# A change to a kernel

A Trainium2 kernel in raw Bass. Each change is traced through the code before it is run; then its result is given, and at the end why.

## The inputs

The reference program's inputs, by name, type and shape:

~~~text
L0_attn_x: float32 [2, 1024, 128]
L0_attn_ln_w: float32 [128]
L0_attn_ln_b: float32 [128]
L0_attn_qkv_w: float32 [384, 128]
L0_attn_qkv_b: float32 [384]
L0_attn_out_w: float32 [128, 128]
L0_attn_out_b: float32 [128]
L0_ffn_gate_w: float32 [128, 64]
L0_ffn_gate_b: float32 [64]
L0_ffn_w1: float32 [64, 128, 512]
L0_ffn_b1: float32 [64, 512]
L0_ffn_w2: float32 [64, 512, 128]
L0_ffn_b2: float32 [64, 128]
L1_attn_W_rvk: float32 [384, 128]
L1_attn_W_out: float32 [128, 128]
L1_attn_time_decay: float32 [128]
L1_attn_time_first: float32 [128]
L1_ffn_Wg: float32 [128, 8]
L1_ffn_W1: float32 [8, 128, 256]
L1_ffn_b1: float32 [8, 256]
L1_ffn_W2: float32 [8, 256, 128]
L1_ffn_b2: float32 [8, 128]
~~~

## The kernel

This version passes the check below. Parts that the changes do not touch are left out, as marked.

~~~python
from contextlib import ExitStack
import concourse.bass as bass
from concourse import mybir
ALU = mybir.AluOpType
ACT = mybir.ActivationFunctionType
AX = mybir.AxisListType.X
F32 = mybir.dt.float32
F16 = mybir.dt.float16
BF16 = mybir.dt.bfloat16
U32 = mybir.dt.uint32
I32 = mybir.dt.int32
P = 128
D = 128
# ... lines 14 to 16 left out
def build(nc, x_d, ln_w_d, ln_b_d, qkv_w_d, qkv_b_d, out_w_d, out_b_d, gate_w_d, gate_b_d, w1_d, b1_d, w2_d, b2_d,
          rvk_w_d, rout_w_d, decay_d, first_d, wg_d, mw1_d, mb1_d, mw2_d, mb2_d, out_d):
    B, N, _ = x_d.shape
    T = B * N
    NT = T // P
    CH = 4
    NC = NT // CH
    BLK = CH * P
# ... lines 25 to 30 left out
    E0, TOPK, CAP, H0 = w1_d.shape[0], 3, 64, w1_d.shape[2]
    SLOTS = E0 * CAP
    NPAIR = E0 // 2
# ... lines 34 to 36 left out
    SCALE = float(HD) ** 0.5
    RING = 4
    ROUNDS = NPAIR // RING
    EARLY = N // BLK
# ... lines 41 to 44 left out
    MOE_END = MOE_FROM + ROUND_TILES * ROUNDS
    def moe_step(n):
        return divmod(n - MOE_FROM, ROUND_TILES) if MOE_FROM <= n < MOE_END else (None, None)
    DOWN = {MOE_FROM + ROUND_TILES * (G + 1) + 2: G for G in range(ROUNDS)}
# ... lines 49 to 52 left out
    TOKENS = {tokens_tile(g): g for g in range(1, NG)}
    def tokens_issued(n):
        return sum(1 for at in TOKENS if at < n)
    def downs_issued(n):
        return sum(1 for at in DOWN if at + 1 < n)
    LATE = (9, 17, 22, 25, 27, 29, 30)
    MIXED = (94, 109, 111, 112, 120, 125)
    PAIRED = LATE + MIXED + tuple(range(MOE_FROM, MOE_END)) + (MOE_END + 2, MOE_END + 3)
# ... lines 61 to 67 stand in the diff
        def sem(name):
            return ctx.enter_context(nc.semaphore(name))
        RA = sb("region_a", [P, 11776])
        RB = sb("region_b", [P, 20480])
        def carve(region, at, words, dt=F32):
            v = region[:, at:at + words]
            return v if dt == F32 else v.bitcast(dt)
        X = carve(RA, 0, 2048).rearrange("p (t d) -> p t d", d=D)
        QKA = carve(RA, 2048, 4096).rearrange("p (s t d) -> p s t d", s=2, d=D)
        KS = carve(RA, 6144, 1024, F16).rearrange("p (n w d) -> p n w d", w=4, d=HD)
        QS = carve(RA, 7168, 1024, F16).rearrange("p (n w d) -> p n w d", w=4, d=HD)
        LG = carve(RA, 8192, 1024).rearrange("p (t e) -> p t e", e=E0)
# ... lines 80 to 86 stand in the diff
        b1_rows = carve(RA, 2048, 512)[0:E0].rearrange("e (m c) -> e c m", c=HC0)
        b1_cols = carve(RA, RW * 3 + 2048, HC0 * E0).rearrange("p (c e) -> p c e", e=E0)
        ring_b2 = carve(RA, 0, RW * RING).rearrange("p (i w) -> p i w", i=RING)[:, :, 2560:2688]
        ring_in = [carve(RA, RW * i + 2688, 128) for i in range(RING)]
        MW1 = carve(RA, 0, 2048).rearrange("p (e h) -> p e h", e=E1)
        MW2 = carve(RA, 2048, 2048).rearrange("p (e c d) -> p e c d", e=E1, d=D)
        KT = carve(RB, 0, 4096, F16).rearrange("p (g n) -> p g n", g=NHG)
        QT = carve(RB, 4096, 4096, F16).rearrange("p (g n) -> p g n", g=NHG)
        VA = carve(RB, 8192, 4096).rearrange("p (t h w) -> p t h w", h=HEADS, w=VW)
        PR = carve(RB, 12288, 8192).rearrange("p (a j n) -> p a j n", a=PBUF, j=HG)
        HN = carve(RB, 12288, 2048).rearrange("p (t d) -> p t d", d=D)
        XNT = carve(RB, 14336, 1024).rearrange("p (a n) -> p a n", a=2)
        HT = carve(RB, 15360, 1024).rearrange("p (a n) -> p a n", a=2)
        TMPs = [TMP, carve(RB, 16384, 1024)]
        KSs = [KS, carve(RB, 17408, 1024, F16).rearrange("p (n w d) -> p n w d", w=4, d=HD)]
        QSs = [QS, carve(RB, 18432, 1024, F16).rearrange("p (n w d) -> p n w d", w=4, d=HD)]
        WL1 = carve(RB, 19456, 512).rearrange("p (j n) -> p j n", n=P)
        HS = carve(RB, 14336, 2048).rearrange("p (a c n) -> p a c n", a=2, c=HC1)
        wkv = [carve(RA, 4096 + 512 * i, 512) for i in range(14)]
        KX, VX, ER, D1, D2, PM, F1, F2, EV, NU, DE, T1, RWa, RWb = wkv
        RWT = [RWa, RWb]
        BASE = sb("base", [P, NT, D])
        XN = sb("xn", [P, NT, D])
        ident = sb("ident", [P, P])
        ident16 = sb("ident16", [P, P], F16)
        before = sb("before", [P, P], BF16)
        ones = sb("ones", [P, P], BF16)
        iota_e = sb("iota_e", [P, E0])
# ... lines 115 to 119 left out
        qkv_b = sb("qkv_b", [P, 3 * D])
        gate_w = sb("gate_w", [P, 2, E0])
        gate_b = sb("gate_b", [P, E0])
        out_b = sb("out_b", [P, D])
        WG = sb("wg", [P, E1])
        MB2 = sb("mb2", [E1, D])
# ... lines 126 to 132 left out
        NB = sb("shift2", [P, NT])
        EPS = sb("eps", [P, 1])
        NQ = sb("norm2", [P, 128])
        NS = sb("norm", [P, 128])
        MX = sb("top", [P, NT, 8])
        IX = sb("top_i", [P, NT, 8], U32)
        IXF = sb("top_if", [P, NT, TOPK])
        GE = sb("gates", [P, NT, TOPK])
# ... lines 141 to 150 stand in the diff
        OTs = sb("av_out", [P, 2, BLK])
        STG = sb("x1_rows", [P, 2560])
        HB = sb("h_rows", [P, RING, H0])
        MIO = sb("slots_io", [P, 2 * RING * P])
        BT = MIO[:, 0:RING * P]
        HTS = XN[:].rearrange("p (i t) d -> p i (t d)", i=RING)
        Y = MIO[:, RING * P:2 * RING * P].rearrange("p (i d) -> p i d", d=D)
        y_even, y_odd = XN[:].rearrange("p t d -> p (t d)")[:, 0:CH * TOPK * D], sb("y_rows", [P, CH * TOPK * D])[:]
        YGS = [r.rearrange("p (t k d) -> p t k d", k=TOPK, d=D) for r in (y_even, y_odd)]
        KSL = sb("k_split", [P, 1024])
        NL = sb("norms_late", [P, NC - EARLY, 128])
        def halves(words):
            return words.bitcast(F16).rearrange("p (n w d) -> p n w d", w=4, d=HD)
# ... lines 164 to 166 left out
        XN2 = carve(STG, 0, 512).rearrange("p (t d) -> p t d", d=D)
        XN2T = carve(STG, 512, 2048).rearrange("p (c n) -> p c n", c=NC)
        GTT = XN[:].rearrange("p t d -> p (t d)")[:, CH * TOPK * D:CH * TOPK * D + BLK]
        OTT = KSL[:, 0:BLK]
# ... lines 171 to 174 left out
        I8 = sb("i8", [P, CH, 8], U32)
# ... lines 176 to 181 left out
        PP, AA, BB = (HB[:].rearrange("p i n -> p (i n)")[:, (BLK + 1) * i:(BLK + 1) * (i + 1)] for i in range(3))
        NEGW = sb("neg_w", [P, 1])
        ps = [ctx.enter_context(nc.psum_tensor(f"bank{i}", [P, 512], F32)) if i > 3 else None for i in range(8)]
        S = ctx.enter_context(nc.psum_tensor("scores", [P, HG, 512], F32))
        for i in range(4):
            ps[i] = S[:, i]
        AV = ps[4]
        DECAY, FIRST, LNW, LNB, VB = (COL[:, 16 + i:17 + i] for i in range(5))
        names = """w_in c_in l1_in mw_in y_out const_ready xn_out base_done pool_chain dve_chain
# ... lines 191 to 197 stand in the diff
        x_in = [sem(f"x_in{c}") for c in range(NC)]
        ring_in_a = [sem(f"ring_a{i}") for i in range(RING)]
        ring_in_b = [sem(f"ring_b{i}") for i in range(RING)]
        ring_in_x = [sem(f"ring_x{i}") for i in range(RING)]
        gathered = [sem(f"gathered{c}") for c in range(NC)]
        out_done = [sem(f"out_done{i}") for i in range(2)]
        def chain(eng, name):
            count = [0]
            def link(ins):
                count[0] += 1
                ins.then_inc(s[name], 1)
                eng.wait_ge(s[name], count[0])
# ... lines 210 to 212 left out
        def _(sp):
            for c in range(NC):
                sp.dma_start(X[:, CH * c:CH * c + CH, :], x_v[:, CH * c:CH * c + CH, :]).then_inc(x_in[c], 16)
            sp.dma_start(WL[:, 3], out_w_d).then_inc(s["w_in"], 16)
            sp.dma_start(qkv_b[:], qkv_b_d.partition_broadcast(P)).then_inc(s["c_in"], 16)
            for h in range(2):
                sp.dma_start(gate_w[:, h], gate_w_d).then_inc(s["c_in"], 16)
            sp.dma_start(gate_b[:], gate_b_d.partition_broadcast(P)).then_inc(s["c_in"], 16)
            sp.dma_start(out_b[:], out_b_d.partition_broadcast(P)).then_inc(s["c_in"], 16)
            for dst, src in ((WL1[:, 0:3], rvk_w_d.rearrange("(j p) d -> p j d", p=P)), (WL1[:, 3], rout_w_d),
                             (SMALL[0:16], mb1_d.rearrange("e (c p) -> (e c) p", p=P)),
                             (SMALL[16:17], decay_d.unsqueeze(0)), (SMALL[17:18], first_d.unsqueeze(0))):
                sp.dma_start(dst, src).then_inc(s["w1_in"], 16)
# ... lines 226 to 231 stand in the diff
            def load_down(m, i):
                sp.dma_start(ring_w2[i].rearrange("p e c d -> p e (c d)"),
                             w2_d[2 * m:2 * m + 2].rearrange("e (p c) d -> p e (c d)", c=HC0)).then_inc(ring_in_b[i], 16)
            def load_shifts(G):
                for e in range(2):
                    first = 2 * RING * G + e
                    sp.dma_start(ring_b2[CAP * e:CAP * e + CAP], b2_d[first:first + 2 * RING - 1:2].partition_broadcast(CAP)
                                 ).then_inc(s["b2_in"], 16)
            sp.wait_ge(s["inverted"], 1)
            sp.wait_ge(s["base_done"], 2 * NC)
            sp.wait_ge(s["late_split"], 2 * (NC - EARLY))
            sp.dma_start(b1_rows.rearrange("e c m -> e m c"), b1_d.rearrange("e (m c) -> e m c", c=HC0)).then_inc(s["b1_in"], 16)
# ... lines 244 to 247 left out
            load_shifts(0)
            for G in range(ROUNDS):
                if G + 1 < ROUNDS:
                    for i in range(RING):
                        sp.wait_ge(s["h_sb"], RING * G + (i + 1))
                        load_up(RING * (G + 1) + i, i)
                if G:
                    sp.wait_ge(s["down_done"], G)
# ... lines 256 to 267 stand in the diff
                sp.dma_start(out_v[:, CH * c:CH * c + CH, :], BASE[:, CH * c:CH * c + CH, :]).then_inc(out_done[c % 2], 16)
            for a in range(2):
                sp.wait_ge(out_done[a], 16 * NC // 2)
        @block.gpsimd
        def _(pool):
            link = chain(pool, "pool_chain")
            g = nc.gpsimd
# ... lines 275 to 280 stand in the diff
            g.affine_select(out=ident16[:], in_=ident16[:], compare_op=ALU.not_equal, fill=1.0, base=0,
                            pattern=[[-1, P]], channel_multiplier=1)
            g.memset(ones[:], 1.0)
# ... lines 284 to 289 stand in the diff
            pool.wait_ge(s["c_in"], 80)
            def late_squares(c):
                pool.wait_ge(s["qkv_sb"], 2 * (c + 1))
                pool.wait_ge(s["nq_ready"], c % 2 + 1)
                qk = QKA[:, :, CH * c:CH * c + CH, :].rearrange("p s t d -> p s (t d)")
                g.tensor_tensor(TMPs[c % 2].rearrange("p (s n) -> p s n", s=2), qk, qk, ALU.mult).then_inc(s["late_in"], 1)
            for c in range(EARLY):
                qa = QKA[:, 0, CH * c:CH * c + CH, :].rearrange("p t (h d) -> p (t h) d", d=HD)
                pool.wait_ge(s["inv_ready"], c + 1)
                g.tensor_tensor(qa, qa, NS[:, 0:64].unsqueeze(2).to_broadcast([P, CH * HEADS, HD]), ALU.mult).then_inc(s["qn_ready"], 1)
                if c == EARLY - 1:
# ... lines 301 to 303 left out
                g.tensor_tensor(qs[:, :, 2:4, :], qa.unsqueeze(2).to_broadcast([P, CH * HEADS, 2, HD]), qs[:, :, 0:2, :],
                                ALU.subtract).then_inc(s["lo_q"], 1)
                if c == 0:
                    late_squares(EARLY)
            pool.wait_ge(s["xn_ready"], NC)
            for c in range(NC):
                rows = slice(CH * c, CH * c + CH)
                g.tensor_tensor(BASE[:, rows, :], X[:, rows, :], XN[:, rows, :], ALU.add).then_inc(s["base_done"], 1)
            for c in range(NC):
                rows = slice(CH * c, CH * c + CH)
                pool.wait_ge(s["base_done"], NC)
                g.tensor_tensor(BASE[:, rows, :], BASE[:, rows, :], out_b[:].unsqueeze(1).to_broadcast([P, CH, D]), ALU.add
                                ).then_inc(s["base_done"], 1)
# ... lines 317 to 337 stand in the diff
                g.tensor_tensor(y, y, GE[:, chunk, :].unsqueeze(3).to_broadcast([P, CH, TOPK, D]), ALU.mult
                                ).then_inc(s["combined"], 1)
                for k in range(TOPK):
                    pool.wait_ge(s["combined"], n + k + 1)
                    g.tensor_tensor(BASE[:, chunk, :], BASE[:, chunk, :], y[:, :, k, :], ALU.add).then_inc(s["combined"], 1)
            def mix(c):
                pool.wait_ge(s["d_ready"], 4 * c + 1)
                if c:
                    pool.wait_ge(s["rw_ready"], c)
                g.tensor_tensor(D2, KX, PP[:, 1:BLK + 1], ALU.subtract).then_inc(s["pool_wkv"], 1)
                pool.wait_ge(s["d_ready"], 4 * c + 3)
                g.tensor_tensor(F1, PP[:, 0:BLK], PM, ALU.subtract).then_inc(s["pool_wkv"], 1)
                pool.wait_ge(s["d_exp"], 4 * c + 2)
                pool.wait_ge(s["vx_sb"], c + 1)
# ... lines 352 to 367 stand in the diff
        @block.scalar
        def _(act):
            a = nc.scalar
            for dst, src in ((WL[:, 0:3], qkv_w_d.rearrange("(j p) d -> p j d", p=P)),
                             (LN_ROWS[0:1], ln_w_d.unsqueeze(0)), (LN_ROWS[1:2], ln_b_d.unsqueeze(0)),
                             (LN_ROWS[2:3], qkv_b_d[2 * D:3 * D].unsqueeze(0))):
                act.dma_start(dst, src).then_inc(s["w_in"], 16)
# ... lines 375 to 408 left out
            def high_keys(c):
                act.wait_ge(s["kn_ready"], c + 1)
                src = QKA[:, 1, CH * c:CH * c + CH, :].rearrange("p t (h d) -> p (t h) d", d=HD)
                a.activation(KSs[c][:, :, 0:4:2, :], src.unsqueeze(2).to_broadcast([P, CH * HEADS, 2, HD]), ACT.Copy).then_inc(s["hi_k"], 1)
            def queries_cols():
                act.wait_ge(s["qt_ps"], 1)
                a.activation(QT[:, :, 0:BLK], S[:, 2:4].rearrange("p b n -> p (b n)").bitcast(F16).rearrange("p (g n) -> p g n", g=NHG),
                             ACT.Copy).then_inc(s["qt_sb"], 1)
            def high_queries(c):
                act.wait_ge(s["qn_ready"], c + 1)
                src = QKA[:, 0, CH * c:CH * c + CH, :].rearrange("p t (h d) -> p (t h) d", d=HD)
                a.activation(QSs[c][:, :, 0:2, :], src.unsqueeze(2).to_broadcast([P, CH * HEADS, 2, HD]), ACT.Copy).then_inc(s["hi_q"], 1)
# ... lines 421 to 460 left out
            act.wait_ge(s["late_sq"], NC - EARLY)
# ... lines 462 to 464 left out
            def exps(n, between=None):
                for h in range(2):
# ... lines 467 to 469 left out
                    if n == PBUF - 1 and h == 0:
                        act.wait_ge(s["qt_ps"], EARLY)
# ... lines 472 to 475 left out
            def gelus(G):
                for i in range(RING):
                    act.wait_ge(s["htr_sb"], RING * G + (i + 1))
                    a.activation(HTS[:, i], HTS[:, i], ACT.Gelu).then_inc(s["gelu_done"], 1)
# ... lines 480 to 564 left out
        def _(dve):
            link = chain(dve, "dve_chain")
            v = nc.vector
            def variances(c):
# ... lines 569 to 575 left out
                v.tensor_scalar(VE[:, CH * c:CH * c + CH], MV[:, CH * c:CH * c + CH, 1], LN_EPS, None, ALU.add).then_inc(s["var_ready"], 1)
            def normalise(c):
                dve.wait_ge(s["std_ready"], c + 1)
                link(v.reciprocal(RS[:, CH * c:CH * c + CH], SD[:, CH * c:CH * c + CH]))
                for t in range(CH * c, CH * c + CH):
                    last = v.tensor_scalar(XN[:, t, :], X[:, t, :], MV[:, t, 0:1], RS[:, t:t + 1], ALU.subtract, ALU.mult)
                last.then_inc(s["xn_ready"], 1)
            def variances2(tiles):
                link(v.tensor_tensor(V2[:, tiles], MV[:, tiles, 1], RS[:, tiles], ALU.mult))
                v.tensor_tensor(V2[:, tiles], V2[:, tiles], RS[:, tiles], ALU.mult).then_inc(s["hvar_ready"], 1)
            def scales2(n, tiles):
                dve.wait_ge(s["hstd_ready"], n)
                link(v.reciprocal(RH[:, tiles], RH[:, tiles]))
                link(v.tensor_tensor(RH[:, tiles], RH[:, tiles], RS[:, tiles], ALU.mult))
                v.scalar_tensor_tensor(NB[:, tiles], MV[:, tiles, 0], -1.0, RH[:, tiles], ALU.mult, ALU.mult).then_inc(s["hscale_ready"], 1)
# ... lines 591 to 605 left out
            def square_sums(c):
                dve.wait_ge(s["sq_ready"], c + 1)
                v.tensor_reduce(NQ[:], TMPs[c % 2].rearrange("p (n d) -> p n d", d=HD), AX, ALU.add).then_inc(s["nq_ready"], 1)
            dve.wait_ge(s["c_in"], 80)
            def projected(c):
                for u in range(2):
                    rows = slice(CH * c + 2 * u, CH * c + 2 * u + 2)
                    dve.wait_ge(s["qkv_ps"], 2 * c + u + 1)
                    v.tensor_tensor(QKA[:, :, rows, :], ps[4 + u][:].rearrange("p (t s d) -> p s t d", t=2, s=2),
                                    qkv_b[:, 0:2 * D].rearrange("p (s d) -> p s d", s=2).unsqueeze(2).to_broadcast([P, 2, 2, D]), ALU.add
                                    ).then_inc(s["qkv_sb"], 1)
                dve.wait_ge(s["lg_ps"], c + 1)
                v.tensor_tensor(LG[:, CH * c:CH * c + CH, :], ps[7][:].rearrange("p (t n) -> p t n", n=P)[:, :, 0:E0],
                                gate_b[:].unsqueeze(1).to_broadcast([P, CH, E0]), ALU.add).then_inc(s["lg_sb"], 1)
            def keys_cols(c):
                dve.wait_ge(s["kt_ps"], c + 1)
                v.tensor_copy(KT[:, :, BLK * c:BLK * c + BLK], S[:, 0:2].rearrange("p b n -> p (b n)").bitcast(F16)
                              .rearrange("p (g n) -> p g n", g=NHG)).then_inc(s["kt_sb"], 1)
            def next_queries():
                dve.wait_ge(s["qt_ps"], 2)
                dst = QT[:, :, BLK:2 * BLK]
                for h in range(2):
                    last = v.tensor_copy(dst[:, 2 * h:2 * h + 2, :], ps[5 + h][:].bitcast(F16).rearrange("p (g n) -> p g n", g=2))
                last.then_inc(s["qt_sb"], 1)
            def unit_length(c):
# ... lines 631 to 635 left out
                v.tensor_tensor(ka, ka, NS[:, 64:128].unsqueeze(2).to_broadcast([P, CH * HEADS, HD]), ALU.mult).then_inc(s["kn_ready"], 1)
            def low_keys(c):
# ... lines 638 to 640 left out
                v.tensor_tensor(k[:, :, 1:4:2, :], ka.unsqueeze(2).to_broadcast([P, CH * HEADS, 2, HD]), k[:, :, 0:4:2, :],
                                ALU.subtract).then_inc(s["lo_k"], 1)
            def late_sums(c):
                dve.wait_ge(s["late_in"], c - EARLY + 1)
                v.tensor_reduce(NL[:, c - EARLY, :], TMPs[c % 2].rearrange("p (n d) -> p n d", d=HD), AX, ALU.add).then_inc(s["late_sq"], 1)
# ... lines 646 to 663 left out
            def late_split(c, si):
                n = CH * HEADS
                parts = {1: (late_k[c - EARLY], slice(0, 4, 2), slice(1, 4, 2)), 0: (late_q[c - EARLY], slice(0, 2), slice(2, 4))}
                dst, hi, lo = parts[si]
                x = QKA[:, si, CH * c:CH * c + CH, :].rearrange("p t (h d) -> p (t h) d", d=HD)
                inv = NL[:, c - EARLY, 64 * si:64 * si + 64].unsqueeze(2).to_broadcast([P, n, HD])
                link(v.tensor_tensor(x, x, inv, ALU.mult))
                x2 = x.unsqueeze(2).to_broadcast([P, n, 2, HD])
                link(v.tensor_copy(dst[:, :, hi, :], x2))
                v.tensor_tensor(dst[:, :, lo, :], x2, dst[:, :, hi, :], ALU.subtract).then_inc(s["late_split"], 1)
            def late_cols(i, c):
                dve.wait_ge(s["late_ps"], i + 1)
                dst = (QT if i % 2 else KT)[:, :, BLK * c:BLK * c + BLK]
                for h in range(2):
                    last = v.tensor_copy(dst[:, 2 * h:2 * h + 2, :], ps[5 + h][:].bitcast(F16).rearrange("p (g n) -> p g n", g=2))
# ... lines 679 to 684 left out
            def divide(g):
# ... lines 686 to 689 left out
                for t in range(CH):
                    last = v.tensor_tensor(OH[:, g // NHG, t, g % NHG, :].rearrange("p (j d) -> p j d", d=HD), o[:, t, :, 0:HD],
                                           sums[:, t, :].unsqueeze(2).to_broadcast([P, HG, HD]), ALU.mult)
                last.then_inc(s["ep_used"], 1)
            dve.wait_ge(s["kt_sb"], EARLY)
# ... lines 695 to 702 left out
            v.tensor_tensor(GE[:], MX[:, :, 0:TOPK], MX[:, :, 0:1].to_broadcast([P, NT, TOPK]), ALU.subtract
                            ).then_inc(s["top_ready"], 1)
            link(v.tensor_copy(IXF[:], IX[:, :, 0:TOPK]))
            for k in range(TOPK):
                last = v.tensor_tensor(EQ[:, k], iota_e[:].unsqueeze(1).to_broadcast([P, NT, E0]),
                                       IXF[:, :, k:k + 1].to_broadcast([P, NT, E0]), ALU.is_equal)
            link(last)
            next_queries()
            link(v.tensor_tensor(MH[:], EQ[:, 0], EQ[:, 1], ALU.add))
            link(v.tensor_tensor(MH[:], MH[:], EQ[:, 2], ALU.add))
            link(v.memset(MPRE[:, 0, :], 0.0))
            for t in range(1, NT):
                last = v.tensor_tensor(MPRE[:, t, :], MPRE[:, t - 1, :], MH[:, t - 1, :], ALU.add)
# ... lines 716 to 719 left out
            link(v.tensor_reduce(GS[:], GE[:], AX, ALU.add))
            link(v.reciprocal(GS[:], GS[:]))
            link(v.tensor_tensor(GE[:], GE[:], GS[:].unsqueeze(2).to_broadcast([P, NT, TOPK]), ALU.mult))
            def slots():
                dve.wait_ge(s["count_ready"], 1)
                dve.wait_ge(s["base_done"], 2 * NC)
                tmp = TMP.rearrange("p (t e) -> p t e", e=E0)
                for k in range(TOPK):
                    for h in range(2):
                        rows = slice(NT // 2 * h, NT // 2 * (h + 1))
# ... lines 730 to 750 stand in the diff
                    dve.wait_ge(s["up_done"], RING * G)
                v.tensor_copy(BT, ps[5][:]).then_inc(s["bt_sb"], 1)
            def shift_cols():
                dve.wait_ge(s["b1_ps"], 1)
                dve.wait_ge(s["slots_ready"], 1)
                v.tensor_copy(b1_cols, ps[5][:, 0:HC0 * E0].rearrange("p (c e) -> p c e", e=E0)).then_inc(s["b1_sb"], 1)
                dve.wait_ge(s["b1_sb"], 1)
            def moe_h(G, i):
                dve.wait_ge(s["up_done"], RING * G + i + 1)
                if G:
                    dve.wait_ge(s["htr_ps"], RING * (G - 1) + i + 1)
                v.tensor_copy(HB[:, i], ps[5 + i % 2][:]).then_inc(s["h_sb"], 1)
            def moe_cols(G, i):
                dve.wait_ge(s["htr_ps"], RING * G + i + 1)
                if i == 0 and G:
                    dve.wait_ge(s["down_done"], G)
                first = 2 * (RING * G + i)
                v.tensor_tensor(HTS[:, i].rearrange("p (c e n) -> p c e n", c=HC0, n=CAP), ps[5 + i % 2][:].rearrange("p (c e n) -> p c e n", c=HC0, n=CAP),
                                b1_cols[:, :, first:first + 2].unsqueeze(3).to_broadcast([P, HC0, 2, CAP]), ALU.add).then_inc(s["htr_sb"], 1)
# ... lines 770 to 780 stand in the diff
                    for t in range(CH * c, CH * c + CH):
                        last = v.scalar_tensor_tensor(BASE[:, t, :], YGS[c % 2][:, t - CH * c, k, :], GE[:, t, k:k + 1], BASE[:, t, :], ALU.mult, ALU.add)
                    if k < TOPK - 1:
                        link(last)
                last.then_inc(s["first_combined"], 1)
                dve.wait_ge(s["first_combined"], c + 1)
            def x1_norm(c):
                chunk = slice(CH * c, CH * c + CH)
                dve.wait_ge(s["x1_ps"], c + 1)
                if c >= 2:
                    dve.wait_ge(s["combined"], (TOPK + 1) * (c - 1))
                xs = BASE[:, chunk, :]
                v.tensor_tensor(xs, xs, ps[5][:].rearrange("p (t d) -> p t d", d=D), ALU.add).then_inc(s["x1_sb"], 1)
# ... lines 794 to 800 left out
                if c >= 2:
                    v.tensor_scalar(MV[:, 0:CH, 1], MV[:, 0:CH, 1], LN_EPS, None, ALU.add).then_inc(s["var2_ready"], 1)
            def inverse_root():
                link(v.tensor_scalar(VN[:], MV[:, 0:CH, 1], LN_EPS, None, ALU.add))
                link(v.tensor_scalar(YN[:].bitcast(U32), VN[:].bitcast(U32), 1, None, ALU.logical_shift_right))
                link(v.tensor_scalar(YN[:].bitcast(I32), YN[:].bitcast(I32), -1.0, 1597463007.0, ALU.mult, ALU.add))
                for i in range(3):
                    link(v.scalar_tensor_tensor(TN[:], YN[:], -0.5, YN[:], ALU.mult, ALU.mult))
                    link(v.tensor_tensor(TN[:], TN[:], VN[:], ALU.mult))
                    link(v.scalar_tensor_tensor(YN[:] if i < 2 else RS[:, 0:CH], TN[:], 1.5, YN[:], ALU.add, ALU.mult))
            def x1_scale(c):
# ... lines 812 to 818 left out
                for t in range(CH):
                    last = v.tensor_scalar(XN2[:, t, :], BASE[:, CH * c + t, :], MV[:, t, 0:1], RS[:, t:t + 1], ALU.subtract, ALU.mult)
                last.then_inc(s["xn2_ready"], 1)
            def attention_rows(c):
# ... lines 823 to 825 left out
                v.tensor_scalar(OTT, ps[6][:], VB, None, ALU.add).then_inc(s["ot_sb"], 1)
# ... lines 827 to 838 left out
            def gates_in(c):
# ... lines 840 to 842 left out
                v.tensor_tensor(L8[:], lg, S4[:].unsqueeze(2).to_broadcast([P, CH, E1]), ALU.subtract).then_inc(s["l8_ready"], 1)
            def gates(c):
                dve.wait_ge(s["p8_exp"], c + 1)
                link(v.tensor_reduce(S4[:], P8[:], AX, ALU.add))
                link(v.reciprocal(S4[:], S4[:]))
                link(v.tensor_tensor(P8[:], P8[:], S4[:].unsqueeze(2).to_broadcast([P, CH, E1]), ALU.mult))
# ... lines 849 to 856 left out
                iota = iota_e[:, 0:E1].unsqueeze(1).to_broadcast([P, CH, E1])
                v.tensor_tensor(g8, iota, I8F[:, :, 0:1].to_broadcast([P, CH, E1]), ALU.is_equal)
                link(v.tensor_tensor(L8[:], iota, I8F[:, :, 1:2].to_broadcast([P, CH, E1]), ALU.is_equal))
                link(v.tensor_tensor(g8, g8, L8[:], ALU.add))
                v.tensor_tensor(g8, g8, P8[:], ALU.mult).then_inc(s["g_ready"], 1)
            def time_mix(c):
                scan = v.tensor_tensor_scan
                dve.wait_ge(s["kx_sb"], c + 1)
                for st, first in ((PP, NEG_BIG), (AA, 0.0), (BB, 0.0)):
                    if (c * BLK) % N == 0:
                        last = v.memset(st[:, 0:1], first)
                    else:
                        last = v.tensor_copy(st[:, 0:1], st[:, BLK:BLK + 1])
                link(last)
                now, new = slice(0, BLK), slice(1, BLK + 1)
                scan(PP[:, new], NEGW[:].to_broadcast([P, BLK]), KX, PP[:, 0:1], ALU.add, ALU.max).then_inc(s["d_ready"], 1)
                dve.wait_ge(s["d_ready"], 4 * c + 1)
                v.scalar_tensor_tensor(D1, PP[:, now], NEGW[:], PP[:, new], ALU.add, ALU.subtract).then_inc(s["d_ready"], 1)
            def time_mix_first(c):
                now = slice(0, BLK)
                v.scalar_tensor_tensor(PM, KX, FIRST, PP[:, now], ALU.add, ALU.max).then_inc(s["d_ready"], 1)
                dve.wait_ge(s["d_ready"], 4 * c + 3)
                v.scalar_tensor_tensor(F2, KX, FIRST, PM, ALU.add, ALU.subtract).then_inc(s["d_ready"], 1)
            def time_mix_states(c):
                scan = v.tensor_tensor_scan
                new = slice(1, BLK + 1)
                dve.wait_ge(s["d_exp"], 4 * c + 2)
                scan(BB[:, new], D1, D2, BB[:, 0:1], ALU.mult, ALU.add)
                dve.wait_ge(s["pool_wkv"], 4 * c + 3)
                link(scan(AA[:, new], D1, EV, AA[:, 0:1], ALU.mult, ALU.add))
            def time_mix_out(c):
                now = slice(0, BLK)
                dve.wait_ge(s["d_exp"], 4 * c + 4)
                v.tensor_tensor(NU, F1, AA[:, now], ALU.mult)
                link(v.tensor_tensor(DE, F1, BB[:, now], ALU.mult))
                link(v.tensor_tensor(DE, DE, F2, ALU.add))
                dve.wait_ge(s["pool_wkv"], 4 * c + 4)
                v.tensor_tensor(NU, NU, T1, ALU.add)
                dve.wait_ge(s["er_sb"], c + 1)
                link(v.scalar_tensor_tensor(DE, ER, 1.0, DE, ALU.add, ALU.mult))
            def time_mix_end(c):
# ... lines 898 to 900 left out
                v.tensor_tensor(RWT[c % 2], NU, DE, ALU.mult).then_inc(s["rw_ready"], 1)
            def accumulate(c, e):
# ... lines 903 to 905 left out
                for t in range(CH):
                    y = BASE[:, CH * c + t, :]
                    last = v.scalar_tensor_tensor(y, ps[4 + 3 * (e % 2)][:, D * t:D * t + D], G8[:, c, t, e:e + 1], y, ALU.mult, ALU.add)
                last.then_inc(s["acc_done"], 1)
                dve.wait_ge(s["acc_done"], E1 * c + e + 1)
            def mixed(c):
                dve.wait_ge(s["fin_ps"], c + 1)
                xs = BASE[:, CH * c:CH * c + CH, :]
                v.tensor_tensor(xs, xs, ps[6][:].rearrange("p (t d) -> p t d", d=D), ALU.add).then_inc(s["fin_sb"], 1)
                dve.wait_ge(s["fin_sb"], c + 1)
            dve.wait_ge(s["decay_exp"], 1)
            link(v.tensor_scalar(NEGW[:], WDEC[:], -1.0, None, ALU.mult))
# ... lines 918 to 1033 left out
        def _(pe):
            mm, tr = nc.tensor.matmul, nc.tensor.transpose
# ... lines 1036 to 1093 left out
            def turn_halves(src, bank, done):
                cols = src.rearrange("p (t g j) w d -> p t g (j w d)", t=CH, g=NHG)
                for g in range(NHG):
                    dst = S[:, bank + g // 2].bitcast(F16).rearrange("p (g t n) -> p g t n", g=2, t=CH)
# ... lines 1098 to 1122 left out
            def next_queries():
# ... lines 1124 to 1127 left out
                for g in range(NHG):
                    dst = ps[5 + g // 2][:].bitcast(F16).rearrange("p (g t n) -> p g t n", g=2, t=CH)
# ... lines 1130 to 1132 left out
            def late_turn(i):
                pe.wait_ge(s["late_split"], i + 1)
                if i:
                    pe.wait_ge(s["late_sb"], i)
                    pe.wait_ge(s["slot_ready"], 1)
                else:
                    pe.wait_ge(s["ranked"], 1)
                cols = (late_q if i % 2 else late_k)[i // 2].rearrange("p (t g j) w d -> p t g (j w d)", t=CH, g=NHG)
                for g in range(NHG):
                    dst = ps[5 + g // 2][:].bitcast(F16).rearrange("p (g t n) -> p g t n", g=2, t=CH)
# ... lines 1143 to 1145 left out
            def scores(n, h, first=False):
                g, st = n // KT_TILES, n % KT_TILES
                c, hg = g // NHG, g % NHG
                keys = slice(N * (c * BLK // N) + P * st, N * (c * BLK // N) + P * st + P)
                if not first:
                    pe.wait_ge(s["exp_done"], 2 * n + (h - 1))
                for j in (2 * h, 2 * h + 1):
                    head = slice(32 * j, 32 * j + 32)
                    last = mm(S[:, j], KT[head, hg, keys], QT[head, hg, BLK * c:BLK * c + BLK], start=True, stop=True)
                last.then_inc(s["qk_ready"], 1)
            def values(n, half):
                g, st = n // KT_TILES, n % KT_TILES
                tile = KT_TILES * (g // NHG * BLK // N) + st
# ... lines 1159 to 1162 left out
                cols = slice(BLK // 2 * half, BLK // 2 * (half + 1))
                for j in range(HG):
                    last = mm(AV[32 * j:32 * j + VW, cols], VA[:, tile, HG * (g % NHG) + j, :], PR[:, st % PBUF, j, cols],
# ... lines 1166 to 1168 left out
            def tokens_out(g, y=0):
                pe.wait_ge(s["a_evac"], g)
                if y:
                    pe.wait_ge(s["y_sb"], y)
# ... lines 1173 to 1175 left out
            def slots_in(G):
                for i in range(RING):
                    pe.wait_ge(ring_in_x[i], 16 * G + 16)
                if G:
                    pe.wait_ge(s["htr_sb"], RING * G - 1)
                else:
                    pe.wait_ge(s["b1_sb"], 1)
                for i in range(RING):
                    last = tr(ps[5][:, P * i:P * i + P], ring_in[i], ident[:])
                last.then_inc(s["bt_ps"], 1)
            def up(G, i):
                pe.wait_ge(ring_in_a[i], 16 * G + 16)
                pe.wait_ge(s["bt_sb"], G + 1)
                if i == 1 and G:
                    pe.wait_ge(s["htr_sb"], RING * G)
                if i >= 2:
                    pe.wait_ge(s["h_sb"], RING * G + (i - 1))
                for e in range(2):
                    last = mm(ps[5 + i % 2][CAP * e:CAP * e + CAP, :], BT[:, P * i + CAP * e:P * i + CAP * e + CAP], ring_w1[i][:, e, :],
                              start=True, stop=True)
                last.then_inc(s["up_done"], 1)
            def hidden(G, i):
                pe.wait_ge(s["h_sb"], RING * G + (i + 1))
                if i < 2:
                    pe.wait_ge(s["h_sb"], RING * G + (i + 3))
                else:
                    pe.wait_ge(s["htr_sb"], RING * G + (i - 1))
# ... lines 1203 to 1205 left out
                last.then_inc(s["htr_ps"], 1)
            def down(G, n, pairs):
                pe.wait_ge(s["ep_used"], tokens_issued(n))
                for i in pairs:
                    pe.wait_ge(s["gelu_done"], RING * G + (i + 1))
                    pe.wait_ge(ring_in_b[i], 16 * G + 16)
                    for c in range(HC0):
                        for e in range(2):
                            last = mm(ps[7][CAP * e:CAP * e + CAP, D * i:D * i + D],
                                      HTS[:, i, P * c + CAP * e:P * c + CAP * e + CAP], ring_w2[i][:, e, c, :],
                                      start=(c == 0), stop=(c == HC0 - 1), skip_group_check=True)
                if RING - 1 in pairs:
                    last.then_inc(s["down_done"], 1)
            def counts():
                pe.wait_ge(s["mask_ready"], 1)
                pe.wait_ge(s["qt_sb"], EARLY)
                for h in range(2):
                    rows = slice(NT // 2 * h, NT // 2 * (h + 1))
                    mm(ps[5 + h][:], before[:], MH[:, rows, :].rearrange("p t e -> p (t e)"), start=True, stop=False)
                    last = mm(ps[5 + h][:], ones[:], MPRE[:, rows, :].rearrange("p t e -> p (t e)"), start=False, stop=True)
                last.then_inc(s["count_ready"], 1)
            def invert():
                pe.wait_ge(s["slots_ready"], 1)
                pe.wait_ge(s["late_sb"], 1)
# ... lines 1230 to 1236 stand in the diff
                pe.wait_ge(s["b1_in"], 16)
                pe.wait_ge(s["late_sb"], 2 * (NC - EARLY))
                for c in range(HC0):
                    last = tr(ps[5][:, E0 * c:E0 * c + E0], b1_rows[:, c, :], ident[0:E0, 0:E0])
                last.then_inc(s["b1_ps"], 1)
            def attention_cols(c):
                pe.wait_ge(s["ep_used"], NHG * (c + 1))
                if c:
                    pe.wait_ge(s["er_sb"], c)
                for t in range(CH):
                    last = tr(ps[6][:, P * t:P * t + P], OH[:, c, t].rearrange("p g w -> p (g w)"), ident[:])
                last.then_inc(s["ot_ps"], 1)
            def attention_out(c):
# ... lines 1250 to 1252 left out
                for t in range(CH):
                    last = mm(ps[5][:, P * t:P * t + P], OTT[:, P * t:P * t + P], WT[:, 3, :], start=True, stop=True)
# ... lines 1255 to 1262 left out
            def rvk(c, j, bank):
                mm(ps[bank][:], WT[:, j, :], XN2T[:, c, :], start=True, stop=True).then_inc(s["rvk_ps"], 1)
            def keys_logits(c):
# ... lines 1266 to 1269 left out
                for t in range(CH):
                    last = mm(ps[5][:, E1 * t:E1 * t + E1], XN2T[:, c, P * t:P * t + P], WG[:], start=True, stop=True)
# ... lines 1272 to 1284 left out
            def finish(c):
# ... lines 1286 to 1290 left out
                for t in range(CH):
                    cols = slice(P * t, P * t + P)
                    mm(ps[6][:, cols], RWT[c % 2][:, cols], WT[:, 7, :], start=(t == 0), stop=False, skip_group_check=True)
                for t in range(CH):
                    cols = slice(P * t, P * t + P)
                    last = mm(ps[6][:, cols], GTT[0:E1, cols], MB2[:], start=False, stop=True, skip_group_check=True)
                last.then_inc(s["fin_ps"], 1)
            def tile(n):
# ... lines 1299 to 1327 left out
                if step == 5:
                    hidden(G, 3)
                    if G + 1 < ROUNDS:
                        slots_in(G + 1)
            pe.wait_ge(s["kt_sb"], EARLY)
# ... lines 1333 to 1338 left out
            for n in range(TILES):
                if n == MOE_FROM:
                    pe.wait_ge(s["late_sb"], 2 * (NC - EARLY))
                if n + 2 == NHG * KT_TILES:
                    pe.wait_ge(s["qt_sb"], EARLY)
# ... lines 1344 to 1380 left out
            def up2(c, e):
                for k in range(HC1):
# ... lines 1383 to 1385 left out
                    mm(ps[2 * (e % 2) + k][:], MW1[:, e, P * k:P * k + P], XN2T[:, c, :], start=True, stop=True).then_inc(s["up2"], 1)
# ... lines 1387 to 1442 left out
~~~

## The check

Each version is built for the chip and then run in the instruction-level simulator with its race detector on. The run must end, and the outputs must be finite and agree with the reference within bounds. A version can fail by a data race, a semaphore race, a deadlock, NaN or inf, wrong values, a read of memory that it has not written, or a refusal by the build. The simulator fills memory that was never written with NaN and refuses most reads of bytes that still belong to an earlier tile.

## Change 1, to the kernel above

~~~diff
--- before.py
+++ after.py
@@ -61,7 +61,7 @@
     x_v = x_d.rearrange("b n d -> (b n) d").rearrange("(t p) d -> p t d", p=P)
     out_v = out_d.rearrange("b n d -> (b n) d").rearrange("(t p) d -> p t d", p=P)
     xn_rows = nc.dram_tensor("xn_rows", [T, D], F32, kind="Internal").ap()
-    slot_out = nc.dram_tensor("slot_out", [SLOTS, D], F32, kind="Internal").ap()
+    token_out = nc.dram_tensor("token_out", [TOPK * T + P, D], F32, kind="Internal").ap()
     with ExitStack() as ctx:
         def sb(name, shape, dt=F32):
             return ctx.enter_context(nc.sbuf_tensor(name, shape, dt))
@@ -80,7 +80,7 @@
         TMP = carve(RA, 9216, 1024)
         EQ = carve(RA, 10240, 1536, BF16).rearrange("p (k t e) -> p k t e", k=TOPK, e=E0)
         RANK = carve(RA, 0, 1536, F16).rearrange("p (k t r) -> p k t r", k=TOPK, r=CAP)
-        WHO = carve(RA, 6144, 1536, F16).rearrange("p (k t e) -> p k t e", k=TOPK, e=E0)
+        WHO = carve(RA, 6144, 3072, F16).rearrange("p (k t v e) -> p k t v e", k=TOPK, v=2, e=E0)
         RW = 2816
         ring_w1 = [carve(RA, RW * i, 1024).rearrange("p (e n) -> p e n", e=2) for i in range(RING)]
         ring_w2 = [carve(RA, RW * i + 1024, 1024).rearrange("p (e c d) -> p e c d", e=2, d=D) for i in range(RING)]
@@ -141,10 +141,11 @@
         GS = sb("gate_sum", [P, NT])
         POS = sb("pos", [P, TOPK, NT])
         VAL = sb("valid", [P, TOPK, NT])
-        SLF = sb("slot_f", [P, TOPK, NT])
-        SLG = sb("slot_gather", [P, TOPK, NT], U32)
         TOK = sb("token", [P, NT])
         IDX = sb("slot_token", [P, NPAIR], U32)
+        SPARE = sb("spare_row", [P, 1])
+        RNK = sb("slot_rank", [P, 2, NPAIR])
+        ROW = sb("slot_row", [P, NPAIR], U32)
         MH = sb("mask_bf", [P, NT, E0], BF16)
         MPRE = sb("mask_prefix", [P, NT, E0], BF16)
         OH = sb("heads_out", [P, NC, CH, NHG, 32])
@@ -191,7 +192,7 @@
             var_ready std_ready xn_ready hvar_ready hstd_ready hscale_ready hn_ready w1_in wt_ps wt_sb xnt_ps xnt_sb hnt_ps ht_sb qkv_ps qkv_sb v_ps v_sb lg_ps lg_sb
             sq_ready nq_ready ns_ready inv_ready kn_ready qn_ready hi_k hi_q lo_k lo_q kt_ps qt_ps kt_sb qt_sb late_in late_sq late_std late_split late_ps late_sb
             qk_ready exp_done av_done a_evac ep_ps ep_used top_ready gexp_ready mask_ready count_ready slots_ready
-            ranked inverted slot_ready b1_in b1_ps b1_sb b2_in bt_ps bt_sb up_done h_sb gelu_done htr_ps htr_sb down_done y_sb
+            ranked inverted slot_ready zero_ready zeroed b1_in b1_ps b1_sb b2_in bt_ps bt_sb up_done h_sb gelu_done htr_ps htr_sb down_done y_sb
             ot_ps ot_sb x1_ps x1_sb var2_ready std2_ready xn2_ready xn2t_ps xn2t_sb lg2_ps l8_ready p8_exp g_ready
             rvk_ps kx_sb vx_sb er_sb gt_ps gt_sb d_ready d_exp combined first_combined pool_wkv rw_ready decay_exp up2 relu_done down2 acc_done fin_ps fin_sb""".split()
         s = {n: sem(n) for n in names}
@@ -226,6 +227,10 @@
             sp.wait_ge(s["xn_ready"], NC)
             sp.dma_start(xn_rows.rearrange("(t p) d -> p t d", p=P), XN[:]).then_inc(s["xn_out"], 16)
             sp.dma_start(WG[:], wg_d).then_inc(s["l1_in"], 16)
+            sp.wait_ge(s["zero_ready"], 1)
+            sp.dma_start(token_out[0:TOPK * T].rearrange("(p a r) d -> p a (r d)", p=P, r=CH),
+                         OH[:, NC - 1].rearrange("p t g w -> p (t g w)").unsqueeze(1).to_broadcast([P, TOPK * T // (P * CH), BLK])
+                         ).then_inc(s["zeroed"], 16)
             sp.dma_start(MB2[:], mb2_d).then_inc(s["l1_in"], 16)
             def load_up(m, i):
                 sp.dma_start(ring_w1[i], w1_d[2 * m:2 * m + 2].rearrange("e p h -> p e h")).then_inc(ring_in_a[i], 16)
@@ -256,12 +261,19 @@
                     for i in range(RING):
                         load_down(RING * G + i, i)
                     sp.wait_ge(s["y_sb"], G)
-                    sp.dma_start(slot_out[P * RING * (G - 1):P * RING * G].rearrange("(i p) d -> p i d", p=P), Y).then_inc(s["y_out"], 16)
                     load_shifts(G)
             sp.wait_ge(s["y_sb"], ROUNDS)
-            sp.dma_start(slot_out[P * RING * (ROUNDS - 1):P * RING * ROUNDS].rearrange("(i p) d -> p i d", p=P), Y).then_inc(s["y_out"], 16)
+            def load_rows(c):
+                rows = token_out[TOPK * BLK * c:TOPK * BLK * (c + 1)].rearrange("(t p k) d -> p t (k d)", p=P, k=TOPK)
+                sp.dma_start(YGS[c % 2].rearrange("p t k d -> p t (k d)"), rows).then_inc(gathered[c], 16)
+            sp.wait_ge(s["y_out"], 16 * RING * ROUNDS)
+            for c in range(EARLY):
+                load_rows(c)
             sp.dma_start(MW1, mw1_d.rearrange("e p h -> p e h")).then_inc(s["mw_in"], 16)
             sp.dma_start(MW2, mw2_d.rearrange("e (c p) d -> p e c d", p=P)).then_inc(s["mw_in"], 16)
+            for c in range(EARLY, NC):
+                sp.wait_ge(s["first_combined"], c - 1)
+                load_rows(c)
             for c in range(NC):
                 sp.wait_ge(s["acc_done"], E1 * (c + 1))
                 sp.wait_ge(s["fin_sb"], c + 1)
@@ -275,6 +287,7 @@
             link(g.memset(ident[:], 0.0))
             g.affine_select(out=ident[:], in_=ident[:], compare_op=ALU.not_equal, fill=1.0, base=0,
                             pattern=[[-1, P]], channel_multiplier=1).then_inc(s["const_ready"], 1)
+            g.memset(OH[:, NC - 1], 0.0).then_inc(s["zero_ready"], 1)
             link(g.memset(VA, 0.0))
             g.memset(VA[:, :, :, HD:HD + 1], 1.0).then_inc(s["const_ready"], 1)
             link(g.memset(ident16[:], 0.0))
@@ -284,6 +297,7 @@
             link(g.memset(before[:], 1.0))
             g.affine_select(out=before[:], in_=before[:], compare_op=ALU.is_gt, fill=0.0, base=0,
                             pattern=[[1, P]], channel_multiplier=-1)
+            g.iota(SPARE[:], [[0, 1]], base=TOPK * T + 1, channel_multiplier=1, allow_small_or_imprecise_dtypes=True)
             g.iota(iota_e[:], [[1, E0]], base=0, channel_multiplier=0, allow_small_or_imprecise_dtypes=True)
             g.iota(TOK[:], [[P, NT]], base=0, channel_multiplier=1, allow_small_or_imprecise_dtypes=True
                    ).then_inc(s["const_ready"], 1)
@@ -317,21 +331,31 @@
             pool.wait_ge(s["xn_out"], 16)
             pool.wait_ge(s["slot_ready"], 1)
             pool.wait_ge(s["late_split"], 2 * (NC - EARLY))
-            for m in range(NPAIR):
-                if m >= RING and m % RING == 0:
-                    pool.wait_ge(s["h_sb"], m)
-                g.indirect_dma_start(ring_in[m % RING], None, xn_rows, bass.IndirectOffsetOnAxis(IDX[:, m:m + 1], 0),
-                                     bounds_check=T - 1, oob_is_err=True).then_inc(ring_in_x[m % RING], 16)
-            pool.wait_ge(s["y_out"], 16 * ROUNDS)
-            def gather(c):
-                for t in range(CH * c, CH * c + CH):
-                    if t > CH * c:
-                        pool.wait_ge(gathered[c], 16 * TOPK * (t - CH * c))
-                    for k in range(TOPK):
-                        g.indirect_dma_start(YGS[c % 2][:, t - CH * c, k, :], None, slot_out, bass.IndirectOffsetOnAxis(SLG[:, k, t:t + 1], 0),
-                                             bounds_check=SLOTS - 1, oob_is_err=True).then_inc(gathered[c], 16)
+            def rows_in(G):
+                if G:
+                    pool.wait_ge(s["h_sb"], RING * G)
+                for i in range(RING):
+                    m = RING * G + i
+                    g.indirect_dma_start(ring_in[i], None, xn_rows, bass.IndirectOffsetOnAxis(IDX[:, m:m + 1], 0),
+                                         bounds_check=T - 1, oob_is_err=True).then_inc(ring_in_x[i], 16)
+            def rows_out(G):
+                pool.wait_ge(s["y_sb"], G + 1)
+                for i in range(RING):
+                    m = RING * G + i
+                    if m:
+                        pool.wait_ge(s["y_out"], 16 * m)
+                    g.indirect_dma_start(token_out, bass.IndirectOffsetOnAxis(ROW[:, m:m + 1], 0), Y[:, i, :], None,
+                                         bounds_check=TOPK * T + P - 1, oob_is_err=True).then_inc(s["y_out"], 16)
+            rows_in(0)
+            rows_in(1)
+            pool.wait_ge(s["zeroed"], 16)
+            for G in range(2, ROUNDS):
+                rows_in(G)
+                rows_out(G - 2)
+            rows_out(ROUNDS - 2)
+            rows_out(ROUNDS - 1)
             def combine(c):
-                pool.wait_ge(gathered[c], 16 * TOPK * CH)
+                pool.wait_ge(gathered[c], 16)
                 chunk = slice(CH * c, CH * c + CH)
                 n = (TOPK + 1) * (c - 2)
                 y = YGS[c % 2]
@@ -352,16 +376,9 @@
                 g.tensor_tensor(EV, D2, VX, ALU.mult).then_inc(s["pool_wkv"], 1)
                 pool.wait_ge(s["d_exp"], 4 * c + 4)
                 g.tensor_tensor(T1, F2, VX, ALU.mult).then_inc(s["pool_wkv"], 1)
-            gather(0)
-            pool.wait_ge(gathered[0], 16 * TOPK * CH)
-            gather(1)
             mix(0)
-            pool.wait_ge(s["first_combined"], 1)
-            gather(2)
+            mix(1)
             combine(2)
-            mix(1)
-            pool.wait_ge(s["first_combined"], 2)
-            gather(3)
             combine(3)
             mix(2)
             mix(3)
@@ -730,21 +747,23 @@
                         last = v.tensor_tensor(tmp[:, rows, :], ps[5 + h][:].rearrange("p (t e) -> p t e", e=E0), EQ[:, k, rows, :], ALU.mult)
                     link(last)
                     link(v.tensor_reduce(POS[:, k, :], tmp, AX, ALU.add))
-                link(v.tensor_scalar(VAL[:], POS[:], float(CAP), None, ALU.is_lt))
-                link(v.tensor_scalar(SLF[:], POS[:], float(CAP - 1), None, ALU.min))
-                ix = IXF[:].rearrange("p t k -> p k t")
-                link(v.scalar_tensor_tensor(SLF[:], ix, float(CAP), SLF[:], ALU.mult, ALU.add))
-                v.tensor_copy(SLG[:], SLF[:]).then_inc(s["ranked"], 1)
+                v.tensor_scalar(VAL[:], POS[:], float(CAP), None, ALU.is_lt).then_inc(s["ranked"], 1)
             def slot_hots():
                 dve.wait_ge(s["ranked"], 1)
                 for k in range(TOPK):
                     v.tensor_tensor(RANK[:, k], iota_e[:, 0:CAP].unsqueeze(1).to_broadcast([P, NT, CAP]),
                                     POS[:, k, :].unsqueeze(2).to_broadcast([P, NT, CAP]), ALU.is_equal)
-                    v.tensor_tensor(WHO[:, k], EQ[:, k], TOK[:].unsqueeze(2).to_broadcast([P, NT, E0]), ALU.mult)
+                    v.tensor_tensor(WHO[:, k, :, 0, :], EQ[:, k], TOK[:].unsqueeze(2).to_broadcast([P, NT, E0]), ALU.mult)
+                    v.tensor_scalar(WHO[:, k, :, 1, :], EQ[:, k], float(k + 1), None, ALU.mult)
                 v.tensor_tensor(GE[:], GE[:], VAL[:].rearrange("p k t -> p t k"), ALU.mult).then_inc(s["slots_ready"], 1)
             def slot_tokens():
                 dve.wait_ge(s["inverted"], 1)
-                v.tensor_copy(IDX[:], ps[6][:, 0:NPAIR]).then_inc(s["slot_ready"], 1)
+                v.tensor_copy(IDX[:], ps[6][:, 0:NPAIR])
+                link(v.tensor_copy(RNK[:, 0], ps[6][:, NPAIR:2 * NPAIR]))
+                link(v.tensor_scalar(RNK[:, 1], RNK[:, 0], 0.5, SPARE[:], ALU.is_lt, ALU.mult))
+                link(v.tensor_tensor(RNK[:, 1], RNK[:, 1], RNK[:, 0], ALU.add))
+                link(v.tensor_scalar(RNK[:, 1], RNK[:, 1], -1.0, None, ALU.add))
+                v.scalar_tensor_tensor(ROW[:], ps[6][:, 0:NPAIR], float(TOPK), RNK[:, 1], ALU.mult, ALU.add).then_inc(s["slot_ready"], 1)
             def moe_in(G):
                 dve.wait_ge(s["bt_ps"], G + 1)
                 if G:
@@ -770,11 +789,11 @@
             def moe_y(G):
                 dve.wait_ge(s["down_done"], G + 1)
                 if G:
-                    dve.wait_ge(s["y_out"], 16 * G)
+                    dve.wait_ge(s["y_out"], 16 * RING * G)
                 dve.wait_ge(s["b2_in"], 32 * (G + 1))
                 v.tensor_tensor(Y, ps[7][:].rearrange("p (i d) -> p i d", d=D), ring_b2, ALU.add).then_inc(s["y_sb"], 1)
             def combine(c):
-                dve.wait_ge(gathered[c], 16 * TOPK * CH)
+                dve.wait_ge(gathered[c], 16)
                 if c:
                     dve.wait_ge(s["first_combined"], c)
                 for k in range(TOPK):
@@ -1230,7 +1249,7 @@
                 for k in range(TOPK):
                     for t in range(NT):
                         for odd in range(2):
-                            last = mm(ps[6][CAP * odd:CAP * odd + CAP, 0:NPAIR], RANK[:, k, t, :], WHO[:, k, t, odd:E0:2],
+                            last = mm(ps[6][CAP * odd:CAP * odd + CAP, 0:2 * NPAIR], RANK[:, k, t, :], WHO[:, k, t, :, odd:E0:2],
                                       start=(k == 0 and t == 0), stop=(k == TOPK - 1 and t == NT - 1), skip_group_check=True)
                 last.then_inc(s["inverted"], 1)
             def shifts():
~~~

### Trace

1. The hunks, in order:
   - `slot_out` [SLOTS, D] becomes `token_out` [TOPK*T+P, D].
   - `WHO` grows from 1536 to 3072 words of RA, with a new axis `v`.
   - `SLF` and `SLG` go; `SPARE`, `RNK` and `ROW` come.
   - Semaphores `zero_ready` and `zeroed` are added.
   - SP zeroes `token_out` from `OH[:, NC-1]`. It drops the Y stores and gets `load_rows`.
   - Pool gets the `OH` memset, the `SPARE` iota, `rows_in`/`rows_out`, and the order mix 0, mix 1, combine 2, combine 3, mix 2, mix 3.
   - DVE changes `slots`, `slot_hots`, `slot_tokens`, and the waits in `moe_y` and `combine`.
   - PE `invert` writes 64 columns of ps[6].

2. Sizes. RANK holds 3072 F16 = 3*NT*64, so NT=16 and T=2048. Old WHO holds 3072 = 3*16*E0, so E0=64. NC is 4, NPAIR 32, ROUNDS 8, RING 4; two EARLY chunks fit `next_queries`. New WHO needs 3*16*2*64 = 6144 F16 = 3072 words, as declared. SBUF: 384 B leave and 388 B come, so growth is negligible.

3. Does the wider WHO hit live bytes? It covers RA 6144..9216: KS, QS, LG. TMP starts at 9216. The new part is half of QS and all of LG. DVE calls `next_queries`, which waits `qt_ps` 2, before the counting, so the first query turn has read QS. LG is written by DVE and the top values made from it are already used in `GE`. The next users of those bytes are ring 2 (5632..8448) and `ring_w1[3]` from 8448. SP waits `inverted` before its loads, and Pool waits `slot_ready`, which follows `inverted`. `late_k` and `late_q` are defined in left-out lines; separate buffers such as KSL and STG exist, and no printed line puts them in this range.

4. Values in invert. WHO v=0 is the token, at most 2047, exact in F16; v=1 is k+1. Each (expert, rank) has at most one token, because ranks come from the union mask MH. The rhs `WHO[:, k, t, :, odd:E0:2]` is [P,2,32], 64 columns for 64. Output rows 0..63 and 64..127 lie in different quadrants, so each half's start clears only its own bits, as the Trainium skill's PSUM page says of a bank × quadrant zero region.

5. Row numbers. A filled slot gives RNK = (k+1)-1 = k and ROW = 3*token+k. An empty one gives 0 + (6145+p) - 1 = 6144+p. The maximum is 6271, equal to `TOPK * T + P - 1`. All values are exact in fp32. Each RNK step is linked to the next. ROW has one PSUM input and one SBUF input, which is legal. `slot_ready` now rises after the last ps[6] read, so `late_turn(1)` stays behind it. SPARE is written just before the `iota_e` iota and the TOK iota that raises `const_ready`, on the same cores for each partition.

6. Could one scatter repeat a row, or two collide? Within one DMA the spare rows differ by p and real rows are unique. Across DMAs empty slots share 6144+p, and Pool waits `y_out` 16*m before DMA m: 16 for m=1, 256 for m=16, 496 for m=31. They are serial, so no partial count can deceive a waiter.

7. Zero fill. OH[:, 3] is 4*4*32 = 512 words; the destination is 128 x 12 x 512 = 6144*128 words. The memset raises `zero_ready`, SP waits 1, and Pool waits `zeroed` 16 before the first scatter. Can `divide` overwrite OH[:, 3] during that read? Group 12 ends near tile 104. MoE tiles end before MIXED starts at 94, and `moe_y(1)` waits `y_out` 64, which needs `zeroed`. That orders it if `moe_y(1)` precedes the divide; the DVE calls are left out, but the down tiles place it so. Dropped assignments read zeros, and GE is zero through VAL.

8. Round handshake. `moe_y(1)` waits 64, all of `rows_out(0)`, which waits `y_sb` 1 and sits behind `rows_in(2)`, needing `h_sb` 8. Those copies belong to round 1, whereas down(1) is placed in round 2. In the middle, `slots_in(4)` at the end of round 3 needs `rows_in(4)`, behind `rows_out(1)`, which needs `y_sb` 2; down(1) was issued in round 2. Last, `rows_out(7)` needs `y_sb` 8, and SP then waits 512 = 16*32. No cycle. Reuse of `ring_in` keeps its full-round `h_sb` wait.

9. Readback. `load_rows(c)` maps row ((4c+t)*128+p)*3+k to [p, t, k], matching ROW. Chunk 0 overwrites XN words 0..1535, last used as HTS by down(7); `y_out` 512 implies that read is done. Chunks 2 and 3 wait `first_combined` 1 and 2, raised by DVE after its reads of the same buffer. Each `gathered[c]` takes one DMA, so 16 is complete. The removed Pool waits on `first_combined` moved to SP. MW1 and MW2 load after every Y add.

10. New Pool order: can mix(1) before combine(2) deadlock? `x1_norm(2)` waits `combined` 4. A cycle would follow if DVE ran it before the time mix of chunk 1. PE `attention_cols(2)` waits `er_sb` 2, so chunk 1's receptance is out before chunk 2's attention is turned. Chunks 2 and 3 also take the `var2_ready` path, apart from the `inverse_root` used in the attention tiles. This points to chunk 1 being mixed first, but the DVE call order is left out and remains the one open point. mix(1) itself needs nothing from combine(2).

11. Neighbours of moved calls. Pool combine(2) needs GE, ordered by `slot_ready`, and BASE, written by Pool with `base_done` waited. Its YGS read is covered by `gathered[2]`. The `combined` counts are unchanged.

12. Weighing. The riskiest new accesses are the scatters sharing spare rows, closed by `pool.wait_ge(s["y_out"], 16 * m)`, and the zero fill, closed by `zeroed`. The remaining doubts are the reordered mix(1) and the unseen late buffers. No printed line fails, so the forecast is a pass.

Verdict before the run: it passes the check (chance of passing: 77 in 100).

### Result

The version passed the check. It also gave the right result on a Trainium2 chip.

## Why change 1 passed

A near version failed with a data race:

~~~text
RaceCondition: Single-core race (core 0)
WRITE(token_out) without proper synchronization with prior op WRITE(token_out) that updates y_out to 16, but this WRITE only waited on y_out >= 0. Both are SDMA packets (numbered per (queue, engine) ring, over the whole run, in the order their producers registered them): prior is packet #12 on SWDGE queue 0 (qPoolDynamic) engine 8; current is packet #13 on SWDGE queue 0 (qPoolDynamic) engine 8: same ring (engine 8), but no packet from #12 up to (not including) #13 carries DMB or WB, and a bit on the later packet itself orders nothing before it. Remedy: DMB or WB on the earlier packet (or one b [cut]
[cut]
~~~

From that version to this one:

~~~diff
--- before.py
+++ after.py
@@ -343,4 +343,6 @@
                 for i in range(RING):
                     m = RING * G + i
+                    if m:
+                        pool.wait_ge(s["y_out"], 16 * m)
                     g.indirect_dma_start(token_out, bass.IndirectOffsetOnAxis(ROW[:, m:m + 1], 0), Y[:, i, :], None,
                                          bounds_check=TOPK * T + P - 1, oob_is_err=True).then_inc(s["y_out"], 16)
~~~

The easiest place to break is `rows_out`. It issues 32 indirect scatters into one DRAM tensor, `token_out`. An empty slot gets RNK 0 + (6145+p) - 1, so ROW is 6144+p, and every scatter with an empty slot on partition p writes the same spare row. A filled slot writes 3*token+k, unique over the whole kernel.

`pool.wait_ge(s["y_out"], 16 * m)` before scatter m keeps this right: 16 before m=1, 64 before m=4, 496 before m=31. Each wait asks for every increment issued so far, so the earlier writes have landed.

The near version lacks exactly these two lines. Its message names a write that "updates y_out to 16", so m=0, and a later one that "only waited on y_out >= 0". That is true of m=1, 2 and 3 in the near version; the consecutive packet numbers point to m=1. Both ran on SWDGE queue 0, engine 8, in packets #12 and #13. The same ring did not order these two writes, and the Trainium skill's DMA page says the same: placing both on the same queue or engine is not a substitute for waiting on the first DMA's completion semaphore.

The message does not name the bytes. Shared spare rows are the likely overlap, or the checker may take the indirect destination as the whole tensor. By the printed code `load_rows` reads only rows 0 to 6143, so the near version might still give right values on a chip; not run.

The trace in hindsight. Step 6 decided it: it found the shared rows 6144+p and closed them with the wait 16*m, recounted as 16, 256 and 496. The recounts of row numbers (maximum 6271), zero fill (128 x 12 x 512), `moe_y(1)` at 64 and the final 512 also hold. 

Step 10 left the DVE call order open; the run ended, so mix(1) before combine(2) makes no deadlock in this build. Step 7's "MoE tiles end before MIXED starts at 94" rests on the values of `MOE_FROM` and `ROUND_TILES`, which are not printed, and step 3 rests on unseen late buffers. The pass reports no race in either.

To carry over. When gathers are replaced by several indirect scatters into one DRAM tensor, work out which rows the padding slots write, and check that scatters which share rows are ordered, as here by a wait for the full completion count of all earlier ones, since sharing a queue and ring does not order such writes.
